# A change to a kernel

A Trainium2 kernel in raw Bass. Each change is traced through the code before it is run; then its result is given, and at the end why.

## The inputs

From the reference program:

~~~python
kernel_name = 'mk_cond_seq_d2_seqx_r8_a44a9b'
~~~

The reference program's inputs, by name, type and shape:

~~~text
x: float32 [16, 128, 128]
cond_1024: float32 [16, 128]
mask_BxS_bk1: bool [16, 128]
L0_cond_norm1_w: float32 [128]
L0_cond_film1_w: float32 [128, 256]
L0_cond_film1_b: float32 [256]
L0_cond_q_w: float32 [128, 128]
L0_cond_q_b: float32 [128]
L0_cond_k_w: float32 [128, 128]
L0_cond_k_b: float32 [128]
L0_cond_v_w: float32 [128, 128]
L0_cond_v_b: float32 [128]
L0_cond_proj_w: float32 [128, 128]
L0_cond_proj_b: float32 [128]
L0_cond_norm2_w: float32 [128]
L0_cond_film2_w: float32 [128, 256]
L0_cond_film2_b: float32 [256]
L0_cond_mlp_w1: float32 [128, 512]
L0_cond_mlp_b1: float32 [512]
L0_cond_mlp_w2: float32 [512, 128]
L0_cond_mlp_b2: float32 [128]
L1_cond_qkv_w: float32 [384, 128]
L1_cond_qkv_b: float32 [384]
L1_cond_proj_w: float32 [128, 128]
L1_cond_proj_b: float32 [128]
L1_cond_fc1_w: float32 [512, 128]
L1_cond_fc1_b: float32 [512]
L1_cond_fc2_w: float32 [128, 512]
L1_cond_fc2_b: float32 [128]
L1_cond_ada_w: float32 [768, 128]
L1_cond_ada_b: float32 [768]
~~~

## The kernel

This version passes the check below. Parts that the changes do not touch are left out, as marked.

~~~python
from contextlib import ExitStack
import concourse.bass as bass
from concourse import mybir
F32 = mybir.dt.float32
F32R = mybir.dt.float32r
BF16 = mybir.dt.bfloat16
I32 = mybir.dt.int32
ALU = mybir.AluOpType
ACT = mybir.ActivationFunctionType
AX = mybir.AxisListType
B, N, C = 16, 128, 128
H, HD = 16, 8
F = 4 * C
FC = F // C
G = 4
EPS = 1e-6
MASKED = -1e9
MASK_ROW, MAX_ROW = 1, 2
TILE, STEP = 32, 4
LEAD = 7
S_BANK = (0, 1, 0, 4)
T_BANK = (2, 5, 2, 3)
UP_BANK = (5, 2, 3, 0, 1) + (4, 2, 3, 0, 1) * 3
DOWN_BANK = (5, 7)
_W = [("cond", B), ("film1", 2 * C), ("cols0", 16), ("film2", 2 * C), ("qt", C), ("kt", C), ("vt", C),
# ... lines 26 to 31 left out
W_ALL = _n
_R = [("proj_b", C), ("mlp_b2", C), ("proj1_b", C), ("fc2_b", C), ("gate_b", 2 * C)]
# ... lines 34 to 37 left out
R_ALL = _n
def build(nc, x, weights, rows, mask, gates, out):
    with ExitStack() as ctx:
        def sb(name, shape, dt=F32):
            return ctx.enter_context(nc.sbuf_tensor(name, shape, dt))
        def sem(name):
            return ctx.enter_context(nc.semaphore(name))
        W = sb("W", [128, W_ALL])
        R = sb("R", [128, R_ALL])
        xs = sb("xs", [N, B, C])
        xb = sb("xb", [N, B, C])
        agg = sb("agg", [N, G, 2])
        mean = sb("mean", [N, 2, B])
        rstd = sb("rstd", [N, 4, B])
        var_eps = sb("var_eps", [N, 4, B])
        mean_sq = sb("mean_sq", [N, G])
        bn = sb("bn", [N, G, 6])
        bn_c = sb("bn_c", [N, 2, 6])
        square_sum = sb("square_sum", [N, G])
        first_sum = sb("first_sum", [N, 2])
        stat = sb("stat", [N, B, 2])
        half = sb("half", [N, B])
        ident = sb("ident", [128, 128])
        xn = [sb(f"xn{u}", [N, G, C]) for u in range(2)]
        hT = [sb(f"hT{u}", [C, G, N]) for u in range(2)]
        scale = sb("scale", [C, 4, B])
        shift = sb("shift", [C, 4, B])
        shared = sb("shared", [128, 8, G, N])
        qT, p0 = ([shared[:, n + u] for u in range(2)] for n in (0, 6))
        flat = shared.rearrange("p a g n -> p (a g n)")
        v0 = [flat[:, 1024 + 520 * u:1024 + 520 * u + 516].rearrange("p (g c) -> p g c", g=G) for u in range(2)]
        folded = flat[:, 2064:2064 + 2 * C + 3]
        wvp, key_row, key_mat, query_key, query_bias = (folded[:, a:b] for a, b in (
            (0, C + 1), (C, C + 1), (C + 1, 2 * C + 1), (2 * C + 1, 2 * C + 2), (2 * C + 2, 2 * C + 3)))
        pT0 = [sb(f"apT{u}", [N, G, N]) for u in range(2)]
        amax = sb("amax", [N, 2, G])
        aden = sb("aden", [N, 2, G])
        arden = sb("arden", [N, 2, G])
        qcol = sb("qcol", [C, N])
        emax = sb("emax", [N, 2, G])
        bias_a = sb("bias_a", [N, C])
        bcol = sb("bcol", [C, N])
        hid = [sb(f"hid{u}", [128, FC, G, N]) for u in range(2)]
        gmul = [sb(f"gmul{u}", [N, G, C]) for u in range(2)]
        cond_e = sb("cond_e", [C, B])
        cond_s = sb("cond_s", [C, B])
        cond_r = sb("cond_r", [C, B])
        silu = sb("silu", [C, B])
        gate_rows = sb("gate_rows", [B, 2, C])
        gate = sb("gate", [N, B, 2, C])
        pbias1 = sb("pbias1", [N, C])
        bcol1 = sb("bcol1", [C, N])
        gtmp = sb("gtmp", [N, G, C])
        mask_i = gate[:, 0:B // 2].rearrange("n b g c -> n (b g c)").bitcast(I32)
        mask_b = sb("mask_b", [128, B, N], BF16)
        mask_ri = sb("mask_ri", [B, N], I32)
        aug = sb("aug", [B, 3, N])
        aug_rows = nc.dram_tensor("aug_rows", (3, B, N), F32, kind="Internal").ap()
# ... lines 96 to 111 left out
        ps = ctx.enter_context(nc.psum_tensor("ps", [128, 8, 512], F32))
        a_products = ps.rearrange("p b n -> p (b n)")[:, 3 * 512 - 129:3 * 512 + 387].rearrange("p (g c) -> p g c", g=G)
        def bank(i):
            return ps[:, i, :].rearrange("p (g n) -> p g n", g=G)
        def w(name, size=C, at=0):
            a = W_AT[name] + at
            return W[:, a:a + size]
        def row(name, size=C, at=0):
            a = R_AT[name] + at
            return R[:, a:a + size]
        def col(name, j):
            return w(name, 1, j)
        COL = {"q_b": 0, "k_b": 1, "v_b": 2, "n1": 3, "n2": 4, "film1": 5, "film2": 7, "mlp_b1": 9}
# ... lines 125 to 134 left out
        PER_GROUP = 2 * G + 2
        def stats_end(k, g):
            n = G * k + g
            return PER_GROUP * (n - 1)
        FILM_BANK = (2, 7)
        K_BANK = (7, 6, 6, 6)
        V_BANK = (4, 6, 6, 6)
        block = ctx.enter_context(nc.Block())
        @block.sync
        def _(sp):
            def load_x(g):
                sp.dma_start(xs[:, G * g:G * g + G], x[:, G * g:G * g + G]).then_inc(s[f"x_in{g}"], 16)
            load_x(0)
            sp.dma_start(W[:, W_AT["qt"]:W_AT["x_end"]], weights[:, W_AT["qt"]:W_AT["x_end"]]).then_inc(s["w_attn0"], 16)
# ... lines 149 to 174 left out
            def spread(to, of, g, signal):
                sp.dma_start(to[0:128:STEP, :, G * g:G * g + G], of[:]).then_inc(s[signal], 16)
            def spread_q(g):
                sp.wait_ge(s["c_q"], g + 1)
                spread(q_pad, q_sb, g, "c_qs")
            def spread_k(g):
                sp.wait_ge(s["c_k"], g + 1)
                spread(k_pad, k_sb, g, "c_ks")
            def shift(b):
                sp.wait_ge(s["c_nm"], b + 1)
                sp.dma_start(q_pad[MAX_ROW:128:TILE, :, b], nmT[b % 2][:]).then_inc(s["c_nms" + "01"[b % 2]], 16)
            spread_q(0)
            spread_k(0)
            for b in range(B):
                if b and b % G == 0 and b // G + 1 < B // G:
                    spread_q(b // G + 1)
                if b % G == 1 and b // G + 1 < B // G:
                    spread_k(b // G + 1)
                shift(b)
                if b == 0:
                    spread_q(1)
            for n, (b, size) in enumerate(((0, G), (G, G), (2 * G, G), (3 * G, 2), (B - 2, 1), (B - 1, 1))):
                sp.wait_ge(s["d_res"], n + 1)
                sp.dma_start(out[:, b:b + size], xs[:, b:b + size]).then_inc(s["y_out"], 16)
            sp.wait_ge(s["y_out"], 6 * 16)
        @block.tensor
        def _(pe):
            mm = nc.tensor.matmul
            def transposes(dst, src, signal):
                for j in range(G):
                    ins = nc.tensor.transpose(dst[:, j], src[:, j], ident[:])
                ins.then_inc(signal, 1)
            def warm(n):
                for _ in range(n):
                    mm(ps[:, 3, 0:N], ident[:], ident[:], start=True, stop=True, skip_group_check=True)
            def film(k):
                for j in range(2):
                    ins = mm(ps[:, FILM_BANK[k], B * (2 * k + j):B * (2 * k + j) + B], w(("film1", "film2")[k], C, C * j),
                             w("cond", B), start=True, stop=True, skip_group_check=True)
                ins.then_inc(s["film_mm"], 1)
            def a_first_norm():
                for j in range(G):
                    pe.wait_ge(s[("a_xn", "a_xd")[j % 2]], j // 2 + 1)
                    ins = nc.tensor.transpose(bank(0 if j < 2 else 4)[:, j], xn[0][:, j], ident[:])
                    if j % 2:
                        ins.then_inc(s[("a_TA", "a_T")[j // 2]], 1)
            def a_first_query():
                pe.wait_ge(s["fold_ok"], 1)
                for half in range(2):
                    pe.wait_ge(s[("a_hd", "a_h")[half]], 1)
                    ins = mm(ps[:, 1, 2 * N * half:2 * N * half + 2 * N], key_mat, hT[0][:, 2 * half:2 * half + 2],
                             start=True, stop=True, skip_group_check=True)
                ins.then_inc(s["a_Q"], 1)
            def a_norm(g):
                pe.wait_ge(s["a_xn"], g + 2)
                transposes(bank(0), xn[g % 2], s["a_T"])
            def a_query(g):
                pe.wait_ge(s["a_h"], g + 1)
                pe.wait_ge(s["a_qT"], g)
                mm(ps[:, 1, :], key_mat, hT[g % 2][:], start=True, stop=True).then_inc(s["a_Q"], 1)
            def a_value(g, js=range(G)):
                pe.wait_ge(s["wvp_ok"], 1)
                if g:
                    pe.wait_ge(s["a_v"], g)
                    pe.wait_ge(s["a_true"], 2 * g)
                for j in js:
                    ins = mm(a_products[:, j], hT[g % 2][:, j], wvp, start=True, stop=True, skip_group_check=True)
                    if j == G - 1:
                        ins.then_inc(s["a_V"], 1)
            def a_scores(g):
                u = g % 2
                pe.wait_ge(s["a_qT"], g + 1)
                for j in range(G):
                    ins = mm(bank(4 + 3 * u)[:, j], qT[u][:, j], hT[u][:, j], start=True, stop=True, skip_group_check=True)
                ins.then_inc(s["a_S"], 1)
            def a_turn(g):
                pe.wait_ge(s["a_exp"], G * (g + 1))
                transposes(bank(5), p0[g % 2], s["a_PT"])
            def a_weighted(g):
                pe.wait_ge(s["a_pT"], g + 1)
                if g:
                    pe.wait_ge(s["a_res"], G * g)
                for j in range(G):
                    ins = mm(bank(6)[:, j], pT0[g % 2][:, j], v0[g % 2][:, j, 0:C], start=True, stop=True, skip_group_check=True)
                ins.then_inc(s["a_PV"], 1)
            def m_norm(p, g, t_bank):
                pe.wait_ge(s[p + "xn"], g + 1)
                if g:
                    pe.wait_ge(s[p + "h"], g)
                transposes(bank(t_bank), xn[g % 2], s[p + "T"])
            def b_up(g, fs=range(FC)):
                for f in fs:
                    if f == 0:
                        pe.wait_ge(s["b_h"], g + 1)
                    if g:
                        pe.wait_ge(s["b_gelu"], FC * (g - 1) + f + 1)
                    elif f == 2:
                        pe.wait_ge(s["a_true"], 8)
                        pe.wait_ge(s["a_v"], 4)
                    mm(ps[:, f, :], w("mlp1", C, C * f), hT[g % 2][:], start=True, stop=True).then_inc(s["b_M1"], 1)
            def b_down(g, js=range(G)):
                pe.wait_ge(s["b_gelu"], FC * (g + 1))
                if g:
                    pe.wait_ge(s["b_res"], g)
                for j in js:
                    for f in range(FC):
                        ins = mm(bank(5)[:, j], hid[g % 2][:, f, j], w("mlp2", C, C * f),
                                 start=(f == 0), stop=(f == FC - 1), skip_group_check=True)
                    if j == (2 if g == 3 else G - 1):
                        ins.then_inc(s["b_M2"], 1)
            def b_down_last():
                pe.wait_ge(s["c_nm"], 2)
                for f in range(FC):
                    ins = mm(ps[:, 6, 0:C], hid[1][:, f, G - 1], w("mlp2", C, C * f),
                             start=(f == 0), stop=(f == FC - 1), skip_group_check=True)
                ins.then_inc(s["b_M2"], 1)
            def d_up(g, f):
                n = FC * g + f
                pe.wait_ge(s["d_h"], g + 1)
                if n == 5:
                    pe.wait_ge(s["c_oT"], 2 * B)
                elif n > 5:
                    pe.wait_ge(s["d_gelu"], n - 4)
                mm(ps[:, UP_BANK[n], :], w("fc1", C, C * f), hT[g % 2][:], start=True, stop=True)\
                    .then_inc(s["d_M1"], 1)
            def d_down(g, o_bank, js=range(G)):
                pe.wait_ge(s["d_gelu"], FC * (g + 1))
                if g > 1:
                    pe.wait_ge(s["d_gm"], g - 1)
                for j in js:
                    for f in range(FC):
                        ins = mm(bank(o_bank)[:, j], hid[g % 2][:, f, j], w("fc2", C, C * f),
                                 start=(f == 0), stop=(f == FC - 1), skip_group_check=True)
                    if j % 2:
                        ins.then_inc(s["d_M2"], 1)
            def d_last(j, o_bank):
                pe.wait_ge(s["d_w2"], j - 1)
                for f in range(FC):
                    ins = mm(bank(o_bank)[:, j], hid[1][:, f, j], hc[j % 2][:, f], start=(f == 0), stop=(f == FC - 1),
                             skip_group_check=True)
                ins.then_inc(s["d_M2"], 1)
            def turn_x(b):
                pe.wait_ge(s["c_xc"], b + 1)
                if b < LEAD + 1:
                    dst = ps[:, 6, N * (b % G):N * (b % G) + N]
                else:
                    dst = ps[:, 7, 2 * N:3 * N]
                nc.tensor.transpose(dst, xc[b % 4][:], ident[:]).then_inc(s["c_Tx"], 1)
            def project_q(g):
                pe.wait_ge(s["c_h"], G * (g + 1))
                mm(ps[:, 6, :], w("q1"), hc[g % 2][:], start=True, stop=True).then_inc(s["c_Q"], 1)
            def project_k(g):
                mm(ps[:, K_BANK[g], :], w("k1"), hc[g % 2][:], start=True, stop=True).then_inc(s["c_K"], 1)
            def project_v(g):
                for j in range(G):
                    ins = mm(bank(V_BANK[g])[:, j], hc[g % 2][:, j], w("v1"), start=True, stop=True,
                             skip_group_check=True)
                ins.then_inc(s["c_V"], 1)
            def second_value(half):
                if half:
                    pe.wait_ge(s["c_vh"], 1)
                for j in (2 * half, 2 * half + 1):
                    mm(ps[:, 7, N * (j % 2):N * (j % 2) + N], hc[1][:, j], w("v1"), start=True, stop=True,
                       skip_group_check=True)
            def heads(held, moved, b, r, t, to):
                some = slice(TILE * r, TILE * r + TILE)
                return mm(bank(to)[:, t], held[some, t, b], moved[some, t, b], start=True, stop=True, skip_group_check=True)
            def score(b, r, t, to):
                return heads(q_pad, k_pad, b, r, t, to)
            def score_t(b, r, t, to):
                return heads(k_pad, q_pad, b, r, t, to)
            def whole_scores(b):
                for t in range(4):
                    for r in range(4):
                        ins = score(b, r, t, r)
                        if t == 3 and r % 2:
                            ins.then_inc(s["c_S"], 1)
            def whole_scores_t(b):
                for t in range(4):
                    for r in range(4):
                        ins = score_t(b, r, t, r)
                        if t == 3 and r > 1:
                            ins.then_inc(s["c_T"], 1)
            def slot(b, e):
                r, q = 2 * e, 2 - 2 * e
                for t in range(4):
                    score(b, r, t, S_BANK[r])
                    score_t(b - 2, q, t, T_BANK[q])
                    one = score(b, r + 1, t, S_BANK[r + 1])
                    two = score_t(b - 2, q + 1, t, T_BANK[q + 1])
                one.then_inc(s["c_S"], 1)
                two.then_inc(s["c_T"], 1)
            def shifted(b):
                pe.wait_ge(s["c_nms" + "01"[b % 2]], 16 * (b // 2 + 1))
            def first_slot(b):
                if b % G == 0:
                    pe.wait_ge(s["c_qs"], 16 * (b // G + 1))
                    pe.wait_ge(s["c_ks"], 16 * (b // G + 1))
                shifted(b - 2)
                pe.wait_ge(s["c_max"], 4 * (b - 1) + (4 if b == 2 else 3))
                if b > 2:
                    pe.wait_ge(s["c_exp"], 4 * (b - 3) + 3)
                slot(b, 0)
            def second_slot(b):
                if b == 2:
                    pe.wait_ge(s["c_v"], 1)
                    pe.wait_ge(s["b_res"], 4)
                pe.wait_ge(s["c_max"], 4 * b + 1)
                pe.wait_ge(s["c_exp"], 4 * (b - 2) + 1)
                slot(b, 1)
            def turn_maxima(b):
                pe.wait_ge(s["c_max"], 4 * b + 4)
                nc.tensor.transpose(ps[0:16, 6 if b else 7, 3 * N:4 * N], nm[b % 2][:], ident[:]).then_inc(s["c_NT"], 1)
            def weighted(b, to):
                v = vx[b // G % 2][:, b % G].rearrange("n (e j s c) -> n e j s c", e=2, j=4, s=2)
                p = pT[b % 2].rearrange("n (e s) j q -> n e j s q", e=2)
                for e in range(2):
                    for s2 in range(2):
                        for j in range(4):
                            ins = mm(ps[32 * j:32 * j + 32, to, N * e:N * e + N], v[:, e, j, s2], p[:, e, j, s2],
                                     start=(s2 == 0), stop=(s2 == 1), skip_group_check=True)
                ins.then_inc(s["c_PV"], 1)
            def back_a(b):
                pe.wait_ge(s["c_oT"], 2 * b + 2)
                if b == 0:
                    pe.wait_ge(s["b_res"], 5)
                if b:
                    pe.wait_ge(s["c_on"], b)
                for e in range(2):
                    ins = nc.tensor.transpose(ps[:, 6, 128 * e:128 * e + 128], oT[b % 2][:, e], ident[:])
                ins.then_inc(s["c_T2"], 1)
            def back_b(b):
                pe.wait_ge(s["c_on"], b + 1)
                if b > 1:
                    pe.wait_ge(s["c_at"], b - 1)
                nc.tensor.transpose(ps[:, 7, N:2 * N], on[b % 2][:].rearrange("n h d -> n (h d)"), ident[:]).then_inc(s["c_T3"], 1)
            def back_c(b):
                pe.wait_ge(s["c_onT"], b + 1)
                mm(ps[:, 7, 0:C], onT[b % 2][:], w("proj1"), start=True, stop=True).then_inc(s["c_pr"], 1)
            def between(b):
                g = b - 1
                if g % G < 3 and g != 2 and g // G + 1 < B // G:
                    pe.wait_ge(s[("c_q", "c_k", "c_v")[g % G]], g // G + 2)
                if b == 13:
# ... lines 419 to 446 left out
                if b == 2:
                    b_down_last()
                project(b)
            def project(b):
                g = b // G + 1
                if g < B // G and b % G < 3 and b != 2:
                    if b:
                        pe.wait_ge(s["c_nm"], b)
                    if b >= 4:
                        pe.wait_ge(s["c_on"], b - 3)
                    (project_q, project_k, project_v)[b % G](g)
            pe.wait_ge(s["ident_ok"], 2)
            warm(10)
            pe.wait_ge(s["w_film"], 16)
            film(0)
            warm(2)
            pe.wait_ge(s["w_attn0"], 16)
            pe.wait_ge(s["qcol_ok"], 1)
            at = 2 * N
            for lhs, rhs, size in ((w("qt"), col("cols0", COL["k_b"]), 1), (w("qt"), w("kt"), C),
                                   (w("kt"), col("cols0", COL["q_b"]), 1), (qcol[:], col("cols0", COL["k_b"]), 1)):
                ins = mm(ps[:, 6, at:at + size], lhs, rhs, start=True, stop=True, skip_group_check=True)
                at += size
            ins.then_inc(s["fold_mm"], 1)
            pe.wait_ge(s["w_film2"], 16)
            film(1)
            a_first_norm()
            mm(ps[:, 5, 0:C], w("vt"), w("proj"), start=True, stop=True, skip_group_check=True).then_inc(s["wvp_mm"], 1)
            pe.wait_ge(s["bcol_ok"], 1)
            pe.wait_ge(s["fold_ok"], 1)
            mm(ps[:, 6, 0:C], bcol[:], w("proj"), start=True, stop=True, skip_group_check=True).then_inc(s["wvp_mm"], 1)
# ... lines 478 to 501 left out
            pe.wait_ge(s["w_ada"], 16)
            pe.wait_ge(s["silu_ok"], 1)
            for n, j in enumerate((1, 4, 0, 3)):
                ins = mm(ps[:, 7, B * n:B * n + B], w("ada", C, C * j), silu[:], start=(n == 0), stop=True,
                         skip_group_check=True)
            for n, j in enumerate((2, 5)):
                mm(ps[0:B, 7, C * n + C:C * n + 2 * C], silu[:], w("ada", C, C * j), start=False, stop=True,
                   skip_group_check=True)
            pe.wait_ge(s["w_block1"], 16)
# ... lines 511 to 604 left out
            for f in range(FC):
                d_up(3, f)
            d_down(2, 5)
            d_down(3, 7, range(2))
            pe.wait_ge(s["d_h"], 4)
            d_last(2, 6)
            d_last(3, 2)
        @block.scalar
        def _(act):
            a = nc.scalar.activation
            act.dma_start(W[:, 0:W_AT["film2"]], weights[:, 0:W_AT["film2"]]).then_inc(s["w_film"], 16)
            act.dma_start(W[:, W_AT["film2"]:W_AT["qt"]], weights[:, W_AT["film2"]:W_AT["qt"]]).then_inc(s["w_film2"], 16)
            act.dma_start(mask_ri[:], mask).then_inc(s["mask_rin"], 16)
            act.wait_ge(s["x_in0"], 16)
            for j in range(2, G):
                a(gtmp[:, j], xs[:, j], ACT.Square, accum_out=first_sum[:, j - 2:j - 1]).then_inc(s["a_sq0"], 1)
            act.wait_ge(s["w_film"], 16)
            a(cond_e[:], w("cond", B), ACT.Exp, scale=-1.0).then_inc(s["silu_e"], 1)
            act.wait_ge(s["ident_ok"], 2)
            a(bcol[:], ident[:], ACT.Identity, bias=col("cols0", COL["v_b"]), scale=0.0).then_inc(s["bcol_ok"], 1)
            def affine(p, g, k, src, js=range(G)):
                act.wait_ge(s[p + "T"], g + 1)
                for j in js:
                    b = G * g + j
                    ins = a(hT[g % 2][:, j], src[:, j], ACT.Identity, bias=shift[:, k, b:b + 1],
                            scale=scale[:, k, b:b + 1])
                ins.then_inc(s[p + "h"], 1)
            def a_q(g):
                act.wait_ge(s["a_Q"], g + 1)
                a(qT[g % 2], bank(1), ACT.Identity, bias=query_key).then_inc(s["a_qT"], 1)
            def a_v(g):
                act.wait_ge(s["a_V"], g + 1)
                a(v0[g % 2][:], a_products, ACT.Copy).then_inc(s["a_v"], 1)
            def a_exp(g):
                u = g % 2
                act.wait_ge(s["a_true"], 2 * g + 2)
                for j in range(G):
                    a(p0[u][:, j], bank(4 + 3 * u)[:, j], ACT.Exp, bias=emax[:, u, j:j + 1],
                      accum_out=aden[:, u, j:j + 1]).then_inc(s["a_exp"], 1)
            act.wait_ge(s["x_in1"], 16)
            act.wait_ge(s["a_sq0"], 2)
            for j in range(G):
                a(gtmp[:, j], xs[:, G + j], ACT.Square, accum_out=square_sum[:, j:j + 1]).then_inc(s["a_sq"], 1)
            act.wait_ge(s["fold_mm"], 1)
            a(folded[:, C:2 * C + 3], ps[:, 6, 2 * N:3 * N + 3], ACT.Copy, scale=C ** -0.5).then_inc(s["fold_ok"], 1)
            act.wait_ge(s["film_ok"], 1)
            affine("a_", 0, 0, bank(4), range(2, G))
            act.wait_ge(s["wvp_mm"], 1)
            a(wvp[:, 0:C], ps[:, 5, 0:C], ACT.Copy).then_inc(s["wvp_ok"], 1)
            act.wait_ge(s["a_pow"], 2)
            for j in range(2, G):
                ins = a(xn[1][:, j], xs[:, G + j], ACT.Copy, scale=rstd[:, 0, G + j:G + j + 1])
            ins.then_inc(s["a_xa"], 1)
            a_q(0)
            affine("a_", 1, 0, bank(0))
            a_v(0)
            for g in range(4):
                a_exp(g)
                if g < 3:
                    a_q(g + 1)
                if g < 2:
                    affine("a_", g + 2, 0, bank(0))
                if g < 3:
                    a_v(g + 1)
                if g == 2:
                    affine("b_", 0, 1, bank(4))
            def b_gelus(g, fs=range(FC)):
                for f in fs:
                    act.wait_ge(s["b_M1"], FC * g + f + 1)
                    if g > 1:
                        act.wait_ge(s["b_M2"], g - 1)
                    a(hid[g % 2][:, f], bank(f), ACT.Gelu, bias=col("cols0", COL["mlp_b1"] + f)).then_inc(s["b_gelu"], 1)
            b_gelus(0)
            affine("b_", 1, 1, bank(4))
            b_gelus(1, range(2))
            affine("b_", 2, 1, bank(4))
            b_gelus(1, range(2, FC))
            b_gelus(2)
            affine("b_", 3, 1, bank(4))
            def front_h(b):
                act.wait_ge(s["c_Tx"], {0: G, G: LEAD + 1}.get(b, b + 1))
                act.wait_ge(s["ada_ok"], 1)
                src = ps[:, 6, N * (b % G):N * (b % G) + N] if b < LEAD + 1 else ps[:, 7, 2 * N:3 * N]
                a(hc[b // G % 2][:, b % G], src, ACT.Identity, bias=shift[:, 2, b:b + 1],
                  scale=scale[:, 2, b:b + 1]).then_inc(s["c_h"], 1)
            def front_k(g):
                act.wait_ge(s["c_K"], g + 1)
                if g:
                    act.wait_ge(s["c_ks"], 16 * g)
                a(k_sb[:], bank(K_BANK[g]), ACT.Identity, bias=col("cols1", COL1["k_b"])).then_inc(s["c_k"], 1)
            def second_v(half):
                v = ps[:, 7, 0:2 * N].rearrange("n (a k d) -> n a k d", k=2, d=HD)
                slots = vx[1][:].rearrange("n b (a z) -> n (b a) z", z=64)[:, 16 * half:16 * half + 16]
                for k in range(2):
                    ins = a(slots[:, :, 48 * k:48 * k + HD], v[:, :, k], ACT.Copy)
                ins.then_inc(s["c_v" if half else "c_vh"], 1)
            def front_v(g):
                act.wait_ge(s["c_V"], g + 1 if g < 2 else g)
                v = ps[:, V_BANK[g], :].rearrange("n (a k d) -> n a k d", k=2, d=HD)
                slots = vx[g % 2][:].rearrange("n b (a z) -> n (b a) z", z=64)
                for k in range(2):
                    ins = a(slots[:, :, 48 * k:48 * k + HD], v[:, :, k], ACT.Copy)
                ins.then_inc(s["c_v"], 1)
            def weights_of(b, r, of):
                act.wait_ge(s["c_T"], 2 * b + (1 if b < B - 2 and r > 1 or r == 2 else 2))
                a(pT[b % 2][:, r], bank(of), ACT.Exp, scale=HD ** -0.5).then_inc(s["c_exp"], 1)
            def turned_o(b):
                act.wait_ge(s["c_T3"], b + 1)
                if b:
                    act.wait_ge(s["c_pr"], b)
                else:
                    act.wait_ge(s["c_Tx"], LEAD + 6)
                a(onT[b % 2][:], ps[:, 7, N:2 * N], ACT.Copy).then_inc(s["c_onT"], 1)
            def back_o(b):
                act.wait_ge(s["c_PV"], b + 1)
                for e in range(2):
                    a(oT[b % 2][:, e], ps[:, 7, N * e:N * e + N], ACT.Copy).then_inc(s["c_oT"], 1)
            def projected(b):
                act.wait_ge(s["c_pr"], b + 1)
                if b > 1:
                    act.wait_ge(s["c_ga"], b - 1)
                a(attn[b % 2][:], ps[:, 7, 0:C], ACT.Copy).then_inc(s["c_at"], 1)
# ... lines 727 to 749 left out
            def d_gelu(g, f):
                n = FC * g + f
                act.wait_ge(s["d_M1"], n + 1)
                if g > 1:
                    act.wait_ge(s["d_M2"], (g - 1) * 2)
                a(hid[g % 2][:, f], bank(UP_BANK[n]), ACT.Gelu_apprx_tanh, bias=col("cols1", COL1["fc1"] + f))\
                    .then_inc(s["d_gelu"], 1)
# ... lines 757 to 770 left out
            def last_exps(b):
                for r in (2, 3, 0, 1):
                    weights_of(b, r, r)
# ... lines 774 to 795 left out
        def _(dve):
# ... lines 797 to 799 left out
            def batch_statistics(k, g, js):
                base = stats_end(k, g) - PER_GROUP
                if base:
                    dve.wait_ge(s["stats_ok"], base)
                for j in js:
                    v.bn_stats(bn[:, j], xs[:, G * g + j]).then_inc(s["stats_ok"], 1)
            def statistics(k, g):
                batch_statistics(k, g, range(G))
                moments(k, g)
            def moments(k, g):
                ok = s["stats_ok"]
                base = stats_end(k, g) - PER_GROUP
                for j in range(G):
                    dve.wait_ge(ok, base + j + 1)
                    v.bn_aggr(agg[:, j], bn[:, j]).then_inc(ok, 1)
                ve = var_eps[:, k, G * g:G * g + G]
                dve.wait_ge(ok, base + 2 * G)
                if k < 2:
                    v.tensor_tensor(mean_sq[:], agg[:, :, 0], agg[:, :, 0], ALU.mult).then_inc(ok, 1)
                    dve.wait_ge(ok, base + 2 * G + 1)
                    v.scalar_tensor_tensor(out=ve, in0=agg[:, :, 1], scalar=EPS, in1=mean_sq[:], op0=ALU.add, op1=ALU.add)\
                        .then_inc(ok, 1)
                else:
                    v.tensor_copy(mean[:, 0, G * g:G * g + G], agg[:, :, 0]).then_inc(ok, 1)
                    v.tensor_scalar(ve, agg[:, :, 1], EPS, None, ALU.add).then_inc(ok, 1)
            def d_norm(g):
                dve.wait_ge(s["d_pow"], g + 1)
                if g > 1:
                    dve.wait_ge(s["d_T"], g - 1)
                for j in range(G):
                    b = G * g + j
                    ins = v.tensor_scalar(xn[g % 2][:, j], xs[:, b], stat[:, b, 0:1], rstd[:, 3, b:b + 1],
                                          ALU.subtract, ALU.mult)
                ins.then_inc(s["d_xn"], 1)
            def film(k):
                dve.wait_ge(s["film_mm"], k + 1)
                c, n = (("film1", "n1"), ("film2", "n2"))[k]
                v.tensor_scalar(scale[:, k, :], ps[:, FILM_BANK[k], 2 * B * k:2 * B * k + B], col("cols0", COL[c]), 1.0,
                                ALU.add, ALU.add).then_inc(s["film_one"], 1)
                v.tensor_scalar(shift[:, k, :], ps[:, FILM_BANK[k], 2 * B * k + B:2 * B * k + 2 * B],
                                col("cols0", COL[c] + 1), None, ALU.add).then_inc(s["film_one"], 1)
                dve.wait_ge(s["film_one"], 2 * k + 2)
                v.tensor_scalar(scale[:, k, :], scale[:, k, :], col("cols0", COL[n]), None, ALU.mult)\
                    .then_inc(s["film_ok"], 1)
            dve.wait_ge(s["x_in0"], 16)
            for j in range(2):
                v.bn_stats(bn[:, j], xs[:, j]).then_inc(s["a_first"], 1)
            for j in range(2):
                dve.wait_ge(s["a_first"], j + 1)
                v.bn_aggr(agg[:, j], bn[:, j]).then_inc(s["a_first"], 1)
            dve.wait_ge(s["a_first"], 4)
            v.tensor_tensor(mean_sq[:, 0:2], agg[:, 0:2, 0], agg[:, 0:2, 0], ALU.mult).then_inc(s["a_first"], 1)
            dve.wait_ge(s["a_first"], 5)
            v.scalar_tensor_tensor(out=var_eps[:, 0, 0:2], in0=agg[:, 0:2, 1], scalar=EPS, in1=mean_sq[:, 0:2],
                                   op0=ALU.add, op1=ALU.add).then_inc(s["a_first"], 1)
            film(0)
            dve.wait_ge(s["a_pow"], 1)
            for j in (1, 3):
                v.tensor_scalar(xn[0][:, j], xs[:, j], rstd[:, 0, j:j + 1], None, ALU.mult).then_inc(s["a_xd"], 1)
            dve.wait_ge(s["a_TA"], 1)
            dve.wait_ge(s["film_ok"], 1)
            for j in range(2):
                ins = v.tensor_scalar(hT[0][:, j], bank(0)[:, j], scale[:, 0, j:j + 1], shift[:, 0, j:j + 1],
                                      ALU.mult, ALU.add)
            ins.then_inc(s["a_hd"], 1)
            dve.wait_ge(s["x_in2"], 16)
            statistics(0, 2)
            dve.wait_ge(s["wvp_mm"], 2)
            dve.wait_ge(s["rows_in"], 16)
            v.tensor_tensor(bias_a[:], ps[:, 6, 0:C], row("proj_b"), ALU.add).then_inc(s["bias_ok"], 1)
            film(1)
            dve.wait_ge(s["silu_e"], 1)
            v.tensor_scalar(cond_s[:], cond_e[:], 1.0, None, ALU.add).then_inc(s["silu_one"], 1)
            dve.wait_ge(s["silu_one"], 1)
            v.reciprocal(cond_r[:], cond_s[:]).then_inc(s["silu_one"], 1)
            dve.wait_ge(s["silu_one"], 2)
            v.tensor_tensor(silu[:], w("cond", B), cond_r[:], ALU.mult).then_inc(s["silu_ok"], 1)
            def a_max(g):
                u = g % 2
                dve.wait_ge(s["a_S"], g + 1)
                v.tensor_reduce(amax[:, u, :], bank(4 + 3 * u), AX.X, ALU.max, negate=True).then_inc(s["a_max"], 1)
                dve.wait_ge(s["a_max"], g + 1)
                dve.wait_ge(s["a_v"], g + 1)
                row_term = a_products[:, :, C]
                v.scalar_tensor_tensor(out=amax[:, u, :], in0=amax[:, u, :], scalar=query_bias, in1=row_term,
                                       op0=ALU.subtract, op1=ALU.subtract).then_inc(s["a_true"], 1)
                dve.wait_ge(s["a_true"], 2 * g + 1)
                v.scalar_tensor_tensor(out=emax[:, u, :], in0=amax[:, u, :], scalar=query_bias, in1=row_term,
                                       op0=ALU.add, op1=ALU.add).then_inc(s["a_true"], 1)
            def a_turn(g):
                dve.wait_ge(s["a_PT"], g + 1)
                v.tensor_copy(pT0[g % 2][:], bank(5)).then_inc(s["a_pT"], 1)
            def a_residual(g):
                u = g % 2
                dve.wait_ge(s["a_exp"], G * (g + 1))
                v.reciprocal(arden[:, u, :], aden[:, u, :]).then_inc(s["a_rden"], 1)
                dve.wait_ge(s["a_rden"], g + 1)
                dve.wait_ge(s["a_xb"], g + 1)
                dve.wait_ge(s["a_PV"], g + 1)
                for j in range(G):
                    b = G * g + j
                    v.scalar_tensor_tensor(out=xs[:, b], in0=bank(6)[:, j], scalar=arden[:, u, j:j + 1], in1=xb[:, b],
                                           op0=ALU.mult, op1=ALU.add).then_inc(s["a_res"], 1)
            a_max(0)
            dve.wait_ge(s["x_in3"], 16)
            statistics(0, 3)
            a_turn(0)
            for g in range(1, 4):
                a_max(g)
                a_residual(g - 1)
                dve.wait_ge(s["a_res"], G * g)
                batch_statistics(1, g - 1, range(G))
                a_turn(g)
                moments(1, g - 1)
            a_residual(3)
            dve.wait_ge(s["a_res"], 4 * G)
            statistics(1, 3)
            def b_residual(g):
                b = G * g
                dve.wait_ge(s["b_M2"], g + 1)
                dve.wait_ge(s["b_xb"], g + 1)
                n = 3 if g == 3 else G
                v.tensor_tensor(xs[:, b:b + n], bank(5)[:, 0:n], xb[:, b:b + n], ALU.add).then_inc(s["b_res"], 1)
                dve.wait_ge(s["b_res"], g + 1)
            def last_residual():
                dve.wait_ge(s["b_M2"], 5)
                v.tensor_tensor(xs[:, B - 1], ps[:, 6, 0:C], xb[:, B - 1], ALU.add).then_inc(s["b_res"], 1)
                dve.wait_ge(s["b_res"], 5)
            def d_residual(g, j, n):
                b = G * g + j
                dve.wait_ge(s["d_M2"], 2 * g + (j + n) // 2)
                rows = slice(j, j + n)
                o = bank(DOWN_BANK[g % 2])[:, rows]
                v.tensor_tensor(gmul[g % 2][:, rows], o, gate[:, b:b + n, 1, :], ALU.mult).then_inc(s["d_gm"], 1)
                dve.wait_ge(s["d_gm"], g + 1 + j // 2)
                dve.wait_ge(s["d_xb"], g + 1)
                v.tensor_tensor(xs[:, b:b + n], gmul[g % 2][:, rows], xb[:, b:b + n], ALU.add).then_inc(s["d_res"], 1)
            dve.wait_ge(s["ada_mm"], 1)
            for n, j in enumerate((1, 4, 0, 3)):
                dst = scale[:, 2 + n, :] if n < 2 else shift[:, n, :]
                ins = v.tensor_scalar(dst, ps[:, 7, B * n:B * n + B], col("cols1", COL1["ada"] + j),
                                      1.0 if n < 2 else 0.0, ALU.add, ALU.add)
            ins.then_inc(s["ada_ok"], 1)
            v.tensor_tensor(gate_rows[:].rearrange("b g c -> b (g c)"), ps[0:B, 7, C:3 * C], row("gate_b", 2 * C)[0:B, :],
# ... lines 944 to 947 left out
            def front_q(g):
                dve.wait_ge(s["c_Q"], g + 1)
                dve.wait_ge(s["maskb_ok"], 1)
                if g:
                    dve.wait_ge(s["c_qs"], 16 * g)
                v.scalar_tensor_tensor(out=q_sb[:], in0=bank(6), scalar=col("cols1", COL1["q_b"]),
                                       in1=mask_b[:, G * g:G * g + G], op0=ALU.add, op1=ALU.mult).then_inc(s["c_q"], 1)
            def maximum(b, r, of):
                dve.wait_ge(s["c_S"], 2 * b + 1 + r // 2)
                v.tensor_reduce(nm[b % 2][:, 4 * r:4 * r + 4], bank(of), AX.X, ALU.max, negate=True).then_inc(s["c_max"], 1)
            def turned_max(b):
                dve.wait_ge(s["c_NT"], b + 1)
                v.tensor_copy(nmT[b % 2][:], ps[0:16, 6 if b else 7, 3 * N:4 * N]).then_inc(s["c_nm"], 1)
            def normalise(b):
                o = ps[:, 6, 0:256].rearrange("n (h z) -> n h z", z=16)
                dve.wait_ge(s["c_T2"], b + 1)
                v.reciprocal(rden[b % 2][:], o[:, :, HD]).then_inc(s["c_rden"], 1)
                dve.wait_ge(s["c_rden"], b + 1)
                v.tensor_tensor(on[b % 2][:], o[:, :, 0:HD], rden[b % 2][:].unsqueeze(2).broadcast_to((N, 16, HD)), ALU.mult)\
                    .then_inc(s["c_on"], 1)
            def next_statistics(b):
                dve.wait_ge(s["c_res"], b + 1)
                v.bn_stats(bn_c[:, b % 2], xs[:, b]).then_inc(s["c_st"], 1)
                dve.wait_ge(s["c_st"], 2 * b + 1)
                v.bn_aggr(stat[:, b], bn_c[:, b % 2]).then_inc(s["c_st"], 1)
            def step(b):
                maximum(b, 0, S_BANK[0])
# ... lines 975 to 987 left out
            def sums(b):
                dve.wait_ge(s["c_PV"], b + 1)
                v.tensor_copy(oT[b % 2][:].rearrange("c e n -> c (e n)"), ps[:, 4, 0:2 * N]).then_inc(s["c_oT"], 2)
            def d_affine(g, of):
                dve.wait_ge(s["d_T"], g + 1)
                for j in range(G):
                    b = G * g + j
                    ins = v.tensor_scalar(hT[g % 2][:, j], bank(of)[:, j], scale[:, 3, b:b + 1], shift[:, 3, b:b + 1],
                                          ALU.mult, ALU.add)
                ins.then_inc(s["d_h"], 1)
# ... lines 998 to 1038 left out
            for j in (2, 3):
                b = 3 * G + j
                dve.wait_ge(s["d_M2"], 6 + j)
                dve.wait_ge(s["d_xb"], 4)
                v.tensor_tensor(xs[:, b], bank(6 if j == 2 else 2)[:, j], xb[:, b], ALU.add).then_inc(s["d_res"], 1)
        @block.gpsimd
        def _(pool):
            p = nc.gpsimd
            p.memset(ident[:], 0.0).then_inc(s["ident_ok"], 1)
            pool.wait_ge(s["ident_ok"], 1)
            p.affine_select(out=ident[:], in_=ident[:], compare_op=ALU.not_equal, fill=1.0, base=0,
                            pattern=[[-1, 128]], channel_multiplier=1).then_inc(s["ident_ok"], 1)
            p.memset(aug[:, 2, :], 1.0).then_inc(s["aug_ok"], 1)
            p.memset(gate[:, B // 2:B].rearrange("n b g c -> n (b g c)"), 0.0).then_inc(s["zero_ok"], 1)
            def root(k, g, signal):
                if k == 0 and g == 0:
                    pool.wait_ge(s["a_sq0"], 2)
                    p.tensor_scalar(var_eps[:, 0, 2:G], first_sum[:], 1.0 / C, EPS, ALU.mult, ALU.add).then_inc(s["a_ms0"], 1)
                    pool.wait_ge(s["a_ms0"], 1)
                    pool.wait_ge(s["a_first"], 6)
                elif k == 0 and g == 1:
                    pool.wait_ge(s["a_sq"], G)
                    p.tensor_scalar(var_eps[:, 0, G:2 * G], square_sum[:], 1.0 / C, EPS, ALU.mult, ALU.add).then_inc(s["a_ms"], 1)
                    pool.wait_ge(s["a_ms"], 1)
                elif k < 3:
                    pool.wait_ge(s["stats_ok"], stats_end(k, g))
                else:
                    pool.wait_ge(s["c_st"], 2 * G * (g + 1))
                    p.tensor_scalar(var_eps[:, k, G * g:G * g + G], stat[:, G * g:G * g + G, 1], 1.0, EPS, ALU.mult, ALU.add)\
                        .then_inc(s["d_var"], 1)
                    pool.wait_ge(s["d_var"], g + 1)
                pool.wait_ge(s["half_ok"], 1)
                p.tensor_tensor(rstd[:, k, G * g:G * g + G], var_eps[:, k, G * g:G * g + G], half[:, 0:G], ALU.pow)\
                    .then_inc(signal, 1)
            def bias_add(g, bias, signal):
                b = G * g
                p.tensor_tensor(xb[:, b:b + G], xs[:, b:b + G], bias.unsqueeze(1).broadcast_to((N, G, C)), ALU.add)\
                    .then_inc(signal, 1)
            def norm(k, g, p_, js=range(G)):
                root(k, g, s[p_ + "pow"])
                pool.wait_ge(s[p_ + "pow"], g + 1)
                if g > 1:
                    pool.wait_ge(s[p_ + "T"], g - 1)
                elif k == 1:
                    pool.wait_ge(s["a_T"], g + 3)
                for j in js:
                    b = G * g + j
                    ins = p.tensor_scalar(xn[g % 2][:, j], xs[:, b], rstd[:, k, b:b + 1], 0.0, ALU.mult, ALU.add)
                ins.then_inc(s[p_ + "xn"], 1)
            pool.wait_ge(s["ident_ok"], 2)
            pool.wait_ge(s["w_film"], 16)
            p.tensor_scalar(qcol[:], ident[:], 0.0, col("cols0", COL["q_b"]), ALU.mult, ALU.add).then_inc(s["qcol_ok"], 1)
            root(0, 0, s["a_pow"])
            pool.wait_ge(s["a_pow"], 1)
            for j in (0, 2):
                p.tensor_scalar(xn[0][:, j], xs[:, j], rstd[:, 0, j:j + 1], 0.0, ALU.mult, ALU.add).then_inc(s["a_xn"], 1)
            norm(0, 1, "a_", range(2))
            norm(0, 2, "a_")
            pool.wait_ge(s["bias_ok"], 1)
            bias_add(0, bias_a[:], s["a_xb"])
            norm(0, 3, "a_")
            for g in range(1, 4):
                bias_add(g, bias_a[:], s["a_xb"])
            def next_bias(g):
                pool.wait_ge(s["a_res"], G * (g + 1))
                bias_add(g, row("mlp_b2"), s["b_xb"])
            pool.wait_ge(s["rows_in"], 16)
            norm(1, 0, "b_")
            next_bias(0)
            pool.wait_ge(s["w_ada"], 16)
            p.tensor_scalar(bcol1[:], ident[:], 0.0, col("cols1", COL1["v_b"]), ALU.mult, ALU.add).then_inc(s["bcol_ok"], 1)
            pool.wait_ge(s["mask_rin"], 16)
            p.tensor_scalar(aug[:, 0, :], mask_ri[:], 1.0, 0.0, ALU.mult, ALU.add).then_inc(s["aug_ok"], 1)
            p.tensor_scalar(aug[:, 1, :], mask_ri[:], -MASKED, MASKED, ALU.mult, ALU.add).then_inc(s["aug_ok"], 1)
            norm(1, 1, "b_")
            next_bias(1)
            pool.wait_ge(s["mask_in"], 16)
            p.tensor_scalar(mask_b[:].rearrange("p b n -> p (b n)"), mask_i, 1.0, 0.0,
                            ALU.mult, ALU.add).then_inc(s["maskb_ok"], 1)
            norm(1, 2, "b_")
            next_bias(2)
            norm(1, 3, "b_")
            next_bias(3)
            def clear_v():
                for u in range(2):
                    p.memset(vx[u][:].rearrange("n b z -> n (b z)"), 0.0).then_inc(s["c_vzero"], 1)
                for u, t in enumerate(vx):
                    pool.wait_ge(s["c_vzero"], u + 1)
                    for k in range(2):
                        z = t[:].rearrange("n b (a z) -> n (b a) z", z=64)[:, :, 48 * k + HD:48 * k + HD + 1]
                        ins = p.memset(z, 1.0)
                    ins.then_inc(s["c_vinit"], 1)
            def front_x(b):
                pool.wait_ge(s["c_pow"], b // G + 1)
                if b > 3:
                    pool.wait_ge(s["c_Tx"], b - 3)
                p.tensor_scalar(xc[b % 4][:], xs[:, b], mean[:, 0, b:b + 1], rstd[:, 2, b:b + 1], ALU.subtract, ALU.mult)\
                    .then_inc(s["c_xc"], 1)
            def prepare(b):
                p.tensor_tensor(gtmp[:, b % 2], gate[:, b, 0, :], pbias1[:], ALU.mult).then_inc(s["c_gp"], 1)
                pool.wait_ge(s["c_gp"], b + 1)
                p.tensor_tensor(xb[:, b], xs[:, b], gtmp[:, b % 2], ALU.add).then_inc(s["c_xb"], 1)
            def residual(b):
                pool.wait_ge(s["c_at"], b + 1)
                p.tensor_tensor(gated[b % 2][:], attn[b % 2][:], gate[:, b, 0, :], ALU.mult).then_inc(s["c_ga"], 1)
                pool.wait_ge(s["c_ga"], b + 1)
                pool.wait_ge(s["c_xb"], b + 1)
                p.tensor_tensor(xs[:, b], gated[b % 2][:], xb[:, b], ALU.add).then_inc(s["c_res"], 1)
            for b in range(LEAD + 1):
                if b == G:
# ... lines 1149 to 1154 left out
            def d_bias(g):
                b = G * g
                pool.wait_ge(s["c_res"], b + G)
                p.tensor_tensor(gtmp[:], gate[:, b:b + G, 1, :], row("fc2_b").unsqueeze(1).broadcast_to((N, G, C)),
                                ALU.mult).then_inc(s["d_gp"], 1)
                pool.wait_ge(s["d_gp"], g + 1)
                p.tensor_tensor(xb[:, b:b + G], xs[:, b:b + G], gtmp[:], ALU.add).then_inc(s["d_xb"], 1)
                pool.wait_ge(s["d_xb"], g + 1)
            def first_norm(g):
                pool.wait_ge(s["d_pow"], g + 1)
                for j in range(G):
                    b = G * g + j
                    ins = p.tensor_scalar(xn[g][:, j], xs[:, b], stat[:, b, 0:1], rstd[:, 3, b:b + 1], ALU.subtract, ALU.mult)
                ins.then_inc(s["d_xn"], 1)
            for b in range(B):
# ... lines 1170 to 1183 left out
                elif b in (13, 14):
                    pool.wait_ge(s["c_V"], G - 1)
                    p.tensor_tensor(hc[(b + 1) % 2][:], w("fc2", F).rearrange("p (f c) -> p f c", f=FC),
                                    gate[:, b + 1, 1, :].unsqueeze(1).broadcast_to((128, FC, C)), ALU.mult).then_inc(s["d_w2"], 1)
                elif b == 15:
                    first_norm(1)
# ... lines 1190 to 1201 left out
def kernel(**inputs):
# ... lines 1203 to 1208 left out
    def columns(*vectors):
        cols = np.concatenate([v.reshape(-1, 128) for v in vectors]).T
        return np.concatenate([cols, np.zeros((128, 16 - cols.shape[1]), np.float32)], axis=1)
# ... lines 1212 to 1234 left out
    aps = [nc.dram_tensor(n, v.shape, mybir.dt.from_np(v.dtype), kind="ExternalInput").ap() for n, v in in_map.items()]
    gates = nc.dram_tensor("gates", (B, 2 * C), F32, kind="Internal").ap()
    out = nc.dram_tensor("out", (N, B, C), F32, kind="ExternalOutput").ap()
# ... lines 1238 to 1241 left out
~~~

## The check

Each version is built for the chip and then run in the instruction-level simulator with its race detector on. The run must end, and the outputs must be finite and agree with the reference within bounds. A version can fail by a data race, a semaphore race, a deadlock, NaN or inf, wrong values, a read of memory that it has not written, or a refusal by the build. The simulator fills memory that was never written with NaN and refuses most reads of bytes that still belong to an earlier tile. The race detector takes semaphore waits and drains, with what follows from them, as order. Queue order serves between TensorE's matmuls and transposes, except in the row-tile case below; on another engine it does not order a compute instruction's write after an earlier compute instruction's read, whatever the distance. It also counts as data races, when nothing orders them, two engines on one PSUM bank and 32-partition quadrant, reads included; two matmuls from different row tiles of one tiling mode into one bank and quadrant; and two Pool instructions in which different Q7 cores both read or both write the same 16 partitions, the cores being counted from each operand's start partition. A wait on an engine's compute instruction covers its earlier compute instructions. Most reads of SBUF or PSUM bytes last written under another tensor's name are refused, padding included.

## Change 1, to the kernel above

~~~diff
--- before.py
+++ after.py
@@ -54,7 +54,7 @@
         bn = sb("bn", [N, G, 6])
         bn_c = sb("bn_c", [N, 2, 6])
         square_sum = sb("square_sum", [N, G])
-        first_sum = sb("first_sum", [N, 2])
+        first_sum = sb("first_sum", [N, G])
         stat = sb("stat", [N, B, 2])
         half = sb("half", [N, B])
         ident = sb("ident", [128, 128])
@@ -227,9 +227,13 @@
                 ins.then_inc(s["a_Q"], 1)
             def a_norm(g):
                 pe.wait_ge(s["a_xn"], g + 2)
-                transposes(bank(0), xn[g % 2], s["a_T"])
+                for j in range(G):
+                    ins = nc.tensor.transpose(bank(5 if g == 1 and j > 1 else 0)[:, j], xn[g % 2][:, j], ident[:])
+                ins.then_inc(s["a_T"], 1)
             def a_query(g):
                 pe.wait_ge(s["a_h"], g + 1)
+                if g == 1:
+                    pe.wait_ge(s["a_hd"], 2)
                 pe.wait_ge(s["a_qT"], g)
                 mm(ps[:, 1, :], key_mat, hT[g % 2][:], start=True, stop=True).then_inc(s["a_Q"], 1)
             def a_value(g, js=range(G)):
@@ -459,7 +463,6 @@
             warm(10)
             pe.wait_ge(s["w_film"], 16)
             film(0)
-            warm(2)
             pe.wait_ge(s["w_attn0"], 16)
             pe.wait_ge(s["qcol_ok"], 1)
             at = 2 * N
@@ -617,10 +620,11 @@
             act.dma_start(mask_ri[:], mask).then_inc(s["mask_rin"], 16)
             act.wait_ge(s["x_in0"], 16)
             for j in range(2, G):
-                a(gtmp[:, j], xs[:, j], ACT.Square, accum_out=first_sum[:, j - 2:j - 1]).then_inc(s["a_sq0"], 1)
+                a(gtmp[:, j], xs[:, j], ACT.Square, accum_out=first_sum[:, j:j + 1]).then_inc(s["a_sq0"], 1)
             act.wait_ge(s["w_film"], 16)
+            act.wait_ge(s["ident_ok"], 2)
+            a(qcol[:], ident[:], ACT.Identity, bias=col("cols0", COL["q_b"]), scale=0.0).then_inc(s["qcol_ok"], 1)
             a(cond_e[:], w("cond", B), ACT.Exp, scale=-1.0).then_inc(s["silu_e"], 1)
-            act.wait_ge(s["ident_ok"], 2)
             a(bcol[:], ident[:], ACT.Identity, bias=col("cols0", COL["v_b"]), scale=0.0).then_inc(s["bcol_ok"], 1)
             def affine(p, g, k, src, js=range(G)):
                 act.wait_ge(s[p + "T"], g + 1)
@@ -656,7 +660,7 @@
                 ins = a(xn[1][:, j], xs[:, G + j], ACT.Copy, scale=rstd[:, 0, G + j:G + j + 1])
             ins.then_inc(s["a_xa"], 1)
             a_q(0)
-            affine("a_", 1, 0, bank(0))
+            affine("a_", 1, 0, bank(0), range(2))
             a_v(0)
             for g in range(4):
                 a_exp(g)
@@ -843,15 +847,8 @@
                     .then_inc(s["film_ok"], 1)
             dve.wait_ge(s["x_in0"], 16)
             for j in range(2):
-                v.bn_stats(bn[:, j], xs[:, j]).then_inc(s["a_first"], 1)
-            for j in range(2):
-                dve.wait_ge(s["a_first"], j + 1)
-                v.bn_aggr(agg[:, j], bn[:, j]).then_inc(s["a_first"], 1)
-            dve.wait_ge(s["a_first"], 4)
-            v.tensor_tensor(mean_sq[:, 0:2], agg[:, 0:2, 0], agg[:, 0:2, 0], ALU.mult).then_inc(s["a_first"], 1)
-            dve.wait_ge(s["a_first"], 5)
-            v.scalar_tensor_tensor(out=var_eps[:, 0, 0:2], in0=agg[:, 0:2, 1], scalar=EPS, in1=mean_sq[:, 0:2],
-                                   op0=ALU.add, op1=ALU.add).then_inc(s["a_first"], 1)
+                v.scalar_tensor_tensor(out=gmul[0][:, j], in0=xs[:, j], scalar=1.0, in1=xs[:, j], op0=ALU.mult, op1=ALU.mult,
+                                       accum_out=first_sum[:, j:j + 1]).then_inc(s["a_first"], 1)
             film(0)
             dve.wait_ge(s["a_pow"], 1)
             for j in (1, 3):
@@ -868,12 +865,11 @@
             dve.wait_ge(s["rows_in"], 16)
             v.tensor_tensor(bias_a[:], ps[:, 6, 0:C], row("proj_b"), ALU.add).then_inc(s["bias_ok"], 1)
             film(1)
-            dve.wait_ge(s["silu_e"], 1)
-            v.tensor_scalar(cond_s[:], cond_e[:], 1.0, None, ALU.add).then_inc(s["silu_one"], 1)
-            dve.wait_ge(s["silu_one"], 1)
-            v.reciprocal(cond_r[:], cond_s[:]).then_inc(s["silu_one"], 1)
-            dve.wait_ge(s["silu_one"], 2)
-            v.tensor_tensor(silu[:], w("cond", B), cond_r[:], ALU.mult).then_inc(s["silu_ok"], 1)
+            dve.wait_ge(s["a_T"], 2)
+            for j in range(2, G):
+                ins = v.tensor_scalar(hT[1][:, j], bank(5)[:, j], scale[:, 0, G + j:G + j + 1], shift[:, 0, G + j:G + j + 1],
+                                      ALU.mult, ALU.add)
+            ins.then_inc(s["a_hd"], 1)
             def a_max(g):
                 u = g % 2
                 dve.wait_ge(s["a_S"], g + 1)
@@ -903,6 +899,12 @@
             a_max(0)
             dve.wait_ge(s["x_in3"], 16)
             statistics(0, 3)
+            dve.wait_ge(s["silu_e"], 1)
+            v.tensor_scalar(cond_s[:], cond_e[:], 1.0, None, ALU.add).then_inc(s["silu_one"], 1)
+            dve.wait_ge(s["silu_one"], 1)
+            v.reciprocal(cond_r[:], cond_s[:]).then_inc(s["silu_one"], 1)
+            dve.wait_ge(s["silu_one"], 2)
+            v.tensor_tensor(silu[:], w("cond", B), cond_r[:], ALU.mult).then_inc(s["silu_ok"], 1)
             a_turn(0)
             for g in range(1, 4):
                 a_max(g)
@@ -1053,9 +1055,9 @@
             def root(k, g, signal):
                 if k == 0 and g == 0:
                     pool.wait_ge(s["a_sq0"], 2)
-                    p.tensor_scalar(var_eps[:, 0, 2:G], first_sum[:], 1.0 / C, EPS, ALU.mult, ALU.add).then_inc(s["a_ms0"], 1)
+                    pool.wait_ge(s["a_first"], 2)
+                    p.tensor_scalar(var_eps[:, 0, 0:G], first_sum[:], 1.0 / C, EPS, ALU.mult, ALU.add).then_inc(s["a_ms0"], 1)
                     pool.wait_ge(s["a_ms0"], 1)
-                    pool.wait_ge(s["a_first"], 6)
                 elif k == 0 and g == 1:
                     pool.wait_ge(s["a_sq"], G)
                     p.tensor_scalar(var_eps[:, 0, G:2 * G], square_sum[:], 1.0 / C, EPS, ALU.mult, ALU.add).then_inc(s["a_ms"], 1)
@@ -1086,8 +1088,6 @@
                     ins = p.tensor_scalar(xn[g % 2][:, j], xs[:, b], rstd[:, k, b:b + 1], 0.0, ALU.mult, ALU.add)
                 ins.then_inc(s[p_ + "xn"], 1)
             pool.wait_ge(s["ident_ok"], 2)
-            pool.wait_ge(s["w_film"], 16)
-            p.tensor_scalar(qcol[:], ident[:], 0.0, col("cols0", COL["q_b"]), ALU.mult, ALU.add).then_inc(s["qcol_ok"], 1)
             root(0, 0, s["a_pow"])
             pool.wait_ge(s["a_pow"], 1)
             for j in (0, 2):
~~~

### Trace

1. Hunks in order, without judgement.
- `first_sum` grows from [N, 2] to [N, G].
- `a_norm(1)` sends j = 2, 3 to bank 5 and j = 0, 1 to bank 0. `a_query(1)` also waits `a_hd` >= 2.
- PE loses `warm(2)`, which wrote bank 3.
- ACT's square sums go to `first_sum` columns 2, 3. `qcol` is written by ACT, and the `ident_ok` wait moves ahead of `cond_e`.
- ACT's `affine("a_", 1, ...)` covers j = 0, 1 only.
- DVE replaces its bn chain for batches 0, 1 by two `scalar_tensor_tensor` with `accum_out`, scratch `gmul[0]`, semaphore `a_first` (6 increments become 2).
- DVE writes `hT[1][:, 2:4]` from bank 5 and increments `a_hd`. The silu chain moves behind `statistics(0, 3)`.
- Pool's first `root` reads all of `first_sum` and waits `a_first` >= 2. Pool loses the `w_film` wait and the `qcol` write.

2. `first_sum`. Who writes each column before the Pool read? ACT, with j = 2, 3, writes columns 2 and 3 and brings `a_sq0` to 2. DVE, with j = 0, 1, writes columns 0 and 1 and brings `a_first` to 2. Pool waits `pool.wait_ge(s["a_sq0"], 2)` and `pool.wait_ge(s["a_first"], 2)`. All four columns are written and ordered, and the two engines write disjoint bytes. Growth is 8 bytes per partition.

3. The values: is mean square what was there? The old code formed var + EPS + mean², which is E[x²] + EPS. The new one is sum/C + EPS over `var_eps[:, 0, 0:G]`, a [N, 4] slice matching `first_sum`. It is the same quantity provided `accum_out` sums the products. The Trainium skill mentions an op that also writes out its accumulator, but does not say which op combines the elements for `scalar_tensor_tensor`; with `op1=ALU.mult`, a product instead of a sum would give wrong values. Whether the builder accepts the argument is likewise not stated. This remains an open risk, with no printed line to contradict the sum. Operands are legal otherwise: both inputs are the same SBUF slice, so they start in one quadrant.

4. Scratch `gmul[0][:, 0:2]`: any overlap? It is next written by `d_residual` on DVE. DVE's `dve.wait_ge(s["film_one"], 2)` in `film(0)` covers the earlier instructions, so the late write is ordered after the scratch write. `xs` reads follow `x_in0` >= 16.

5. Removed bn chain: which waits went with it? `bn`, `agg` and `mean_sq` are first touched now by `statistics(0, 2)`. `stats_end(0, 2)` = 10, so base is 0 and no wait is taken; with no earlier access none is needed. `statistics(0, 3)` has base 10, met by group 2's ten increments. The only printed wait on `a_first` is the new 2. No count is left unreachable in the printed lines.

6. `qcol` on ACT: `Identity` with scale 0.0 and bias q_b gives q_b in every column, since `ident` is finite. `cols0` lies below `film2`, inside the `w_film` load, which ACT has waited for; `ident_ok` >= 2 precedes. PE waits `qcol_ok` >= 1, which ACT alone now raises. Can this cycle? ACT has waited `x_in0`, `w_film` and `ident_ok`, none of which needs PE. Pool's dropped `w_film` wait protected only `qcol`: its next readers of W are behind `w_ada`, and rows are behind `rows_in` or `bias_ok`.

7. Bank 5. Earlier accesses are the PE write `ps[:, 5, 0:C]` and ACT's read into `wvp`. Does `a_norm(1)` write bank 5 while ACT reads it? `a_norm` itself waits only `a_xn` >= 3, Pool's two singles plus `norm(0, 1)`. ACT writes `xn[1][:, 2:4]` after the `wvp` copy and raises `a_xa`. The call of `a_norm(1)` and the wait on `a_xa` are in lines 478 to 501, left out. The passing kernel already had to order ACT's `xn[1]` writes before those transposes; any wait on that ACT instruction or a later one covers the earlier `wvp` copy, as the check states. So bank 5 is free of ACT when j = 2 is written.

8. DVE's read of bank 5. `a_T` counts 1 at `a_first_norm` (j = 3) and 2 at `a_norm(1)`, so `dve.wait_ge(s["a_T"], 2)` orders it after all four transposes. The next PE write into bank 5 is `a_turn(0)`, which waits `a_exp` >= 4; `a_exp(0)` waits `a_true` >= 2, raised by `a_max(0)`, which DVE issues later and whose completion covers the read. ACT meanwhile reads bank 0, another bank.

9. `hT[1]` in full. ACT writes j = 0, 1 (`a_h` becomes 2), DVE writes j = 2, 3 (`a_hd` becomes 2). `a_query(1)` waits `a_h` >= 2 and `a_hd` >= 2. `a_value(1)` waits `a_true` >= 2, also after DVE's write. `a_scores(1)` waits `a_qT` >= 2, which follows `a_query(1)`. The scale indices G + j are 6 and 7, and `scale[:, 0]` and `shift[:, 0]` are behind DVE's own `film_one` and `film_ok` waits. ACT's rewrite for g = 3 comes after `a_exp(1)`, which needs `a_true` 4. `a_first_query`'s `a_hd` >= 1 is met first by the hT[0] pair, since DVE alone increments in order.

10. Deadlock from DVE's new wait on `a_T` 2 ahead of `a_max(0)`? ACT already waits `a_T` >= 2 in `affine(1)` before `a_v(0)`, and `a_max(0)` waits `a_v` >= 1 before it raises `a_true`. So in the passing program `a_norm(1)` could not depend on `a_true`, and nothing printed on PE waits `a_max`. DVE's preceding waits (`x_in2`, `wvp_mm`, `film_mm`) come from PE work ahead of this. No cycle.

11. Moved silu: PE waits `silu_ok` before the ada matmuls into bank 7. `a_max(0)` needs `a_scores(0)` and `a_value(0)` from PE. Could PE reach the silu wait first? The calls lie in left-out lines, but DVE reads the ada columns of bank 7 only after the attention phase, and `a_scores(1)` and `a_scores(3)` write bank 7. The ada matmuls must therefore follow those scores, so `a_scores(0)` is already issued. The chain itself needs only `silu_e`, raised early by ACT, and its internal waits 1 and 2 remain.

12. Bank 0 and bank 3. `a_norm(2)` overwrites bank 0; its guard against ACT's shortened read is still `a_h` >= 2 in `a_query(1)`, whose place in the order is not printed but unchanged. Dropping `warm(2)` removes writes that nobody reads and no increment.

13. Weighing: no race, cycle or unwritten byte follows from the printed lines. The riskiest new access is the bank 5 write and DVE read, closed by `dve.wait_ge(s["a_T"], 2)` on one side and by `a_turn`'s `a_exp` wait on the other. What remains is the meaning of `accum_out` with `op1` mult, which would show as wrong values or a build refusal. The forecast is that the version passes.

Verdict before the run: it passes the check (chance of passing: 80 in 100).

### Result

The version passed the check. It also gave the right result on a Trainium2 chip.

## Why change 1 passed

A near version failed with a data race:

~~~text
PsumBankConflict: PSUM bank conflict (core 0): Activation READ(ps) and the earlier DVE READ(ps) both use PSUM bank 0, partitions 0-31, and nothing orders them: the earlier instruction is DVE instruction #27 and engine Activation is only synchronized with DVE instructions through #11.
[cut]
~~~

From that version to this one:

~~~diff
--- before.py
+++ after.py
@@ -228,5 +228,7 @@
             def a_norm(g):
                 pe.wait_ge(s["a_xn"], g + 2)
-                transposes(bank(0), xn[g % 2], s["a_T"])
+                for j in range(G):
+                    ins = nc.tensor.transpose(bank(5 if g == 1 and j > 1 else 0)[:, j], xn[g % 2][:, j], ident[:])
+                ins.then_inc(s["a_T"], 1)
             def a_query(g):
                 pe.wait_ge(s["a_h"], g + 1)
@@ -866,5 +868,5 @@
             dve.wait_ge(s["a_T"], 2)
             for j in range(2, G):
-                ins = v.tensor_scalar(hT[1][:, j], bank(0)[:, j], scale[:, 0, G + j:G + j + 1], shift[:, 0, G + j:G + j + 1],
+                ins = v.tensor_scalar(hT[1][:, j], bank(5)[:, j], scale[:, 0, G + j:G + j + 1], shift[:, 0, G + j:G + j + 1],
                                       ALU.mult, ALU.add)
             ins.then_inc(s["a_hd"], 1)
~~~

The delicate place is the split of group 1's evacuation: ACT takes `range(2)` of `affine("a_", 1, 0, bank(0), range(2))` and DVE takes `range(2, G)`. Both are released by the same event, `a_T` reaching 2, and nothing orders one against the other.

The line that keeps it right is `bank(5 if g == 1 and j > 1 else 0)[:, j]` in `a_norm`, with DVE reading `bank(5)[:, j]`. The two engines then read different banks.

The near version left all four transposes in bank 0, and DVE read `bank(0)[:, j]`. Its message reports an Activation read and an earlier DVE read of bank 0, partitions 0-31, unordered. The pair is these two evacuations. ACT is ordered after DVE's `hT[0]` reads of bank 0 through `a_hd`, `a_Q` and `a_q(0)`, which fits "through #11"; the second `hT[1]` read comes sixteen instructions later, at #27, and ACT's later reads of bank 0 follow `a_true` 2. Disjoint columns did not help. The deciding rule, in the message and in the Trainium skill's PSUM page, goes by bank and 32-partition quadrant, reads against reads included. Before the change ACT alone evacuated group 1.

Bank 5 is free afterwards until `a_turn(0)`: its wait on `a_exp` 4 follows `a_true` 2, which DVE raises in `a_max(0)`, after its bank 5 reads. Before them, ACT reads bank 5 for `wvp`; the ordering against `a_norm(1)` lies in left-out lines, and the run reported no conflict there.

The trace in hindsight. The forecast was right. Step 8 decided it: DVE's bank 5 reads wait for `a_T` 2, the next PE write is held behind `a_max(0)`, and ACT is reading bank 0 meanwhile. It noted the separation in one clause without saying that a shared bank would have raced.

One sentence of step 10 is false: it says that DVE's waits on `x_in2`, `wvp_mm` and `film_mm` come from PE work, but `x_in2` is raised by a DMA in `load_x`. The list also leaves out `rows_in`. The conclusion of that step, that there is no cycle, stands. 

Step 7 rested on the left-out wait for `a_xa`, step 11 on the left-out calls around the silu wait, and step 12 on the unprinted place of `a_query(1)`. The pass settles step 3's doubt: `accum_out` with `op1=ALU.mult` builds, and the results agree with the reference, so it sums.

To carry over. When one PSUM evacuation is split between ScalarE and VectorE under a common semaphore, check that the two halves lie in different banks (or quadrants), since disjoint columns of one bank still collide, even read against read. Then check who last read the new bank and who writes it next.
